# Five graph attention passes over 6250 nodes and 106250 edges

A Trainium2 kernel in raw Bass, and a series of changes to it. Each change is traced through the code, then its result is given.

`prepare` runs one block in which the sync queue streams edge features, TensorE transposes and projects them, ScalarE stores the result in `edge_gate`, and VectorE and the pool queue sort the nodes by degree and write the batch records `meta_d` and `rec_d`. Each `edge_pass` walks these records with `QS` = 4 slots: the sync queue loads `meta` and `rec`, the pool queue gathers source rows into `got`, VectorE forms logits with a running maximum, and ScalarE takes `Exp`. VectorE, helped by ScalarE in the `grand` pass, then writes the weighted rows, TensorE sums eight of them at a time into the PSUM tensors `acc`, and VectorE adds the sums to the node totals. Within a block, work on different queues is ordered by counted semaphores such as `rec_in`, `got_in`, `here`, `lg_done`, `ex_done`, `acc_done` and `batch_done`.

## The inputs

The reference program's inputs, by name, type and shape:

~~~text
x: float32 [6250, 128]
src: int32 [106250]
dst: int32 [106250]
edge_attr_128: float32 [106250, 128]
L0_gnn_Wq: float32 [128, 128]
L0_gnn_Wk: float32 [128, 128]
L0_gnn_Wv: float32 [128, 128]
L0_gnn_Wnode: float32 [128, 128]
L0_gnn_Wedge: float32 [8, 128]
L0_gnn_Wgate: float32 [8, 128]
L1_gnn_W: float32 [128, 128]
L1_gnn_att_src: float32 [4, 32]
L1_gnn_att_dst: float32 [4, 32]
L2_gnn_W_src: float32 [128, 128]
L2_gnn_W_dst: float32 [128, 128]
L2_gnn_att: float32 [4, 32]
L2_gnn_bias: float32 [128]
L2_gnn_bn_gamma: float32 [128]
L2_gnn_bn_beta: float32 [128]
L3_gnn_Wq: float32 [64, 128]
L3_gnn_bq: float32 [64]
L3_gnn_Wk: float32 [64, 128]
L3_gnn_bk: float32 [64]
L3_gnn_Wv: float32 [64, 128]
L3_gnn_bv: float32 [64]
~~~

## The kernel

This version passes the check below. Parts that the changes do not touch are left out, as marked.

~~~python
from contextlib import ExitStack
import concourse.bass as bass
from concourse import mybir
F32 = mybir.dt.float32
BF16 = mybir.dt.bfloat16
I32 = mybir.dt.int32
ALU = mybir.AluOpType
ACT = mybir.ActivationFunctionType
X_AXIS = mybir.AxisListType.X
P = 128
N = 6250
E = 106250
F = 128
T = -(-N // P)
NPAD = T * P
LAST = N - (T - 1) * P
GT = 7
NG = T // GT
SLOTS = 8
RING = 8
BATCH = 2
QS = RING // BATCH
BJ = BATCH * SLOTS
BUCKETS = 64
BLK = 250
NBLK = E // BLK
O_W = F + 8
LIST_W = 112
CAP = P * LIST_W
TILE_BASE = 64
REC = 36
FIRST_AT = BJ
MASK_AT = 20
MASKED = -3.0e38
LOWEST = -1.0e37
# ... lines 36 to 39 left out
ER = 10
E_MAIN = E // P // ER * ER
ESTEPS = E_MAIN // ER
FS = 6
E_TAIL = E - P * E_MAIN
# ... lines 45 to 49 left out
def build(nc, x, src, dst, edge_attr, w, out):
    ctx = ExitStack()
    with ctx:
        c = Core()
        c.nc = nc
        def sb(name, shape, dt=F32, where=ctx):
            return where.enter_context(nc.sbuf_tensor(name, shape, dt))
        def sem(name, where=ctx):
            return where.enter_context(nc.semaphore(name))
# ... lines 59 to 61 left out
        def dram(name, shape, dt=F32):
            return nc.dram_tensor(name, shape, dt).ap()
        c.samples_d = dram("samples_d", [1, NBLK], I32)
        c.src_pad = dram("src_pad", [E + 16], I32)
        c.src_win = dram("src_win", [E + 1, SLOTS], I32)
        c.edge_gate = dram("edge_gate", [E + SLOTS, 16])
        c.gate_win = dram("gate_win", [E + 1, SLOTS * 16])
        c.order = dram("order", [NPAD, 4], I32)
        c.meta_d = dram("meta_d", [(CAP + RING) // BATCH, BATCH * 4], I32)
        c.rec_d = dram("rec_d", [(CAP + RING) // BATCH, P, REC], I32)
# ... lines 72 to 119 left out
        def _(pool):
            nc.gpsimd.iota(c.slot[:], pattern=[[1, SLOTS]], base=0, channel_multiplier=0,
                           allow_small_or_imprecise_dtypes=True)
            nc.gpsimd.iota(c.diag[:], pattern=[[1, P]], base=0, channel_multiplier=-1,
                           allow_small_or_imprecise_dtypes=True).then_inc(iota_done, 1)
        @block.vector
        def _(dve):
            nc.vector.memset(c.ones[:], 1.0)
            nc.vector.memset(c.valid[:], 0.0)
            nc.vector.memset(c.eps[:], 1e-5)
            dve.drain()
            nc.vector.memset(c.valid[0:LAST - LAST % 32, :], 1.0)
            dve.wait_ge(iota_done, 1)
            nc.vector.tensor_scalar(c.ident[:], c.diag[:], 0.0, None, ALU.is_equal)
            dve.drain()
            nc.vector.tensor_reduce(c.valid[96:P, 0:1], c.ident[96:P, 0:LAST], X_AXIS, ALU.add)
            dve.drain()
            nc.vector.tensor_scalar(c.valid[96:P, :], c.ones[96:P, :], c.valid[96:P, 0:1], None,
                                    ALU.mult).then_inc(made, 1)
PE_DEGREES = 18
PE_COUNTS = 20
PE_TALLEST = 36
PE_BEFORE = 43
CHUNKS = 7
WIN_EVERY = 4
def prepare(c):
    nc, w, sem = c.nc, c.w, c.sem
    with ExitStack() as local:
        sb = lambda n, s, d=F32: c.sb(n, s, d, local)
        ps = lambda n, s: local.enter_context(nc.psum_tensor(n, s, F32))
# ... lines 150 to 161 left out
        tr_done, tr_copied, mm_done, res_done = sem("eg_tr"), sem("eg_copied"), sem("eg_mm"), sem("eg_res")
        res_out = [sem(f"res_out{i}") for i in range(2)]
        heads_out, heads_in, pads = sem("heads_out"), sem("heads_in"), sem("pads")
        wins, gwins, zero_done = sem("wins"), sem("gwins"), sem("zero_done")
        ea = c.edge_attr[0:P * E_MAIN, :].rearrange("(s p r) f -> s p r f", p=P, r=ER)
        eg = c.edge_gate[0:P * E_MAIN, :].rearrange("(s p r) f -> s p r f", p=P, r=ER)
        node = sb("node", [P, T])
# ... lines 169 to 176 left out
        B, CH = BUCKETS, BUCKETS * T // CHUNKS
# ... lines 178 to 204 left out
        LW = LIST_W
# ... lines 206 to 232 left out
        HI = RING // 2
# ... lines 234 to 238 left out
        maskf = rec[:].bitcast(F32)
        def res_count(i, par):
            return 16 * ((i + 1) // 2 + 1 if par == 0 else i // 2)
        with nc.Block() as block:
            @block.sync
            def _(sp):
# ... lines 245 to 251 left out
                sp.dma_start(c.src_pad[0:E].rearrange("(a b) -> a b", a=50),
                             c.src.rearrange("(a b) -> a b", a=50)).then_inc(pads, 16)
                sp.wait_ge(zero_done, 1)
                sp.dma_start(c.src_pad[E:E + 16].rearrange("(a b) -> a b", a=1), zeros_i[:]).then_inc(pads, 16)
                sp.dma_start(c.edge_gate[E:E + SLOTS, :].rearrange("(o a) b -> o (a b)", o=1), zeros[:]).then_inc(pads, 16)
                for i in range(2):
                    sp.dma_start(feat[:, i, :, :], ea[i]).then_inc(feat_in[i], 16)
                sp.wait_ge(pads, 48)
                h = E // 2
                for a, b in ((0, h), (h, E + 1)):
                    sp.dma_start(c.src_win[a:b, :], bass.AP(c.src_pad.tensor, a, [[1, b - a], [1, SLOTS]])).then_inc(wins, 16)
                at = n_win = 0
                def gate_windows(steps, end):
                    for par in range(2):
                        sp.wait_ge(res_out[par], res_count(steps, par))
                    sp.dma_start(c.gate_win[at:end, :], bass.AP(c.edge_gate.tensor, 16 * at, [[16, end - at], [1, 16 * SLOTS]])).then_inc(gwins, 16)
                    return end
                for i in range(2, ESTEPS):
                    if i >= FS:
                        sp.wait_ge(tr_done, 3 * (i - FS + 1))
                    sp.dma_start(feat[:, i % FS, :, :], ea[i]).then_inc(feat_in[i % FS], 16)
                    done = i - FS - 1
                    if done >= WIN_EVERY and done % WIN_EVERY == 0:
                        at = gate_windows(done, done * P * ER - SLOTS)
                        n_win += 1
                gate_windows(ESTEPS, E + 1)
                sp.wait_ge(wins, 32)
                sp.wait_ge(gwins, 16 * (n_win + 1))
            @block.tensor
            def _(pe):
                def degrees():
                    pe.wait_ge(mats, 1)
                    nc.tensor.matmul(pn, up1[:], c.start[:], start=True, stop=False)
                    nc.tensor.matmul(pn, up127[:], nxt[:], start=False, stop=True).then_inc(shifted, 1)
                def counts(k):
                    if k == 0:
# ... lines 288 to 291 left out
                    nc.tensor.matmul(pc[0][:, 0:CH], ones_b[:], part, start=True, stop=True)
                    nc.tensor.matmul(pc[1][:, 0:CH], below[:], part, start=True, stop=True).then_inc(counted, 1)
                def tallest():
                    pe.wait_ge(ids_done, 1)
                    nc.tensor.transpose(pt, c.deg[:], c.ident[:]).then_inc(tr, 1)
                    pe.wait_ge(dj_done, 1)
                    nc.tensor.matmul(pj, c.ones[0:T, :], dj[:].rearrange("a b t -> a (b t)"), start=True, stop=True).then_inc(bcast, 1)
                def rows_before():
                    pe.wait_ge(rows_done, 1)
                    nc.tensor.matmul(pcum, before[:], cum[:, LW // RING - 1, :], start=True, stop=True).then_inc(rows_sum, 1)
                beside = {PE_DEGREES: degrees, PE_TALLEST: tallest, PE_BEFORE: rows_before}
                pe.wait_ge(w_in, 48)
                nc.tensor.transpose(pT[0][:, 0, 0:16], w_eg[:], c.ident[0:16, 0:16])
                nc.tensor.transpose(pT[0][:, 1, 0:E_TAIL], tailf[0:E_TAIL, :], c.ident[0:E_TAIL, 0:E_TAIL]).then_inc(w_ready, 1)
                pe.wait_ge(w_t, 1)
                nc.tensor.matmul(pO[0][0:E_TAIL, 0, :], featT[:, 0, 0, 0:E_TAIL], w_egT[:], start=True, stop=True).then_inc(w_ready, 1)
                def project_step(i):
                    pe.wait_ge(tr_copied, 3 * (i + 1))
                    if i != 1:
                        pe.wait_ge(res_done, max(i, 1))
                    for r in range(ER):
                        mm = nc.tensor.matmul(pO[i % 2][:, r, :], featT[:, i % 2, r, :], w_egT[:], start=True, stop=True)
                    mm.then_inc(mm_done, 1)
                for i in range(ESTEPS):
                    pe.wait_ge(feat_in[i % FS], 16 * (i // FS + 1))
                    for q, (a, b) in enumerate(((0, 4), (4, 8), (8, ER))):
                        if i:
# ... lines 319 to 333 left out
            def _(act):
# ... lines 335 to 340 left out
                act.wait_ge(res_done, 1)
                act.dma_start(c.edge_gate[P * E_MAIN:E, :], res[0:E_TAIL, 0, 0, :]).then_inc(res_out[0], 16)
                def results(i):
                    act.wait_ge(mm_done, i + 1)
                    n = (i // 2 + (1 if i % 2 == 0 else 0))
                    if n:
                        act.wait_ge(res_out[i % 2], 16 * n)
                    nc.scalar.copy(res[:, i % 2, :, 0:8], pO[i % 2][:, :, 0:8])
                    nc.scalar.activation(res[:, i % 2, :, 8:16], pO[i % 2][:, :, 8:16], ACT.Sigmoid).then_inc(res_done, 1)
                    act.wait_ge(res_done, i + 2)
                    act.dma_start(eg[i], res[:, i % 2, :, :]).then_inc(res_out[i % 2], 16)
                for i in range(ESTEPS):
                    for q, (a, b) in enumerate(((0, 4), (4, 8), (8, ER))):
# ... lines 354 to 360 left out
                for par in range(2):
                    act.wait_ge(res_out[par], res_count(ESTEPS, par))
            @block.gpsimd
            def _(pool):
                io = dict(allow_small_or_imprecise_dtypes=True)
                nc.gpsimd.iota(node[:], pattern=[[P, T]], base=0, channel_multiplier=1, **io)
                nc.gpsimd.iota(cls_io[:], pattern=[[1, B]], base=0, channel_multiplier=0, **io)
                nc.gpsimd.iota(item[:], pattern=[[1, LW]], base=0, channel_multiplier=LW, **io).then_inc(node_done, 1)
                dst_rows = c.dst.rearrange("(b r) -> b r", r=BLK)
                for g in range(NG):
# ... lines 371 to 373 left out
                    for k in range(GT):
                        i = g * GT + k
                        pool.indirect_dma_start(out=rows[:, g % 2, k, :], out_offset=None, in_=dst_rows,
                                                in_offset=bass.IndirectOffsetOnAxis(ap=blk_i[:, i:i + 1], axis=0)).then_inc(rows_in[g % 2], 16)
                pool.wait_ge(rank_done, 1)
                with pool.Fori(0, NG) as g:
# ... lines 380 to 390 left out
                for i in range(T):
                    n = LAST if i == T - 1 else P
                    pool.indirect_dma_start(out=c.X[0:n, i, :], out_offset=None, in_=c.x,
                                            in_offset=bass.IndirectOffsetOnAxis(ap=c.ids[0:n, i:i + 1], axis=0)).then_inc(x_in, 16)
                pool.wait_ge(meta_done, 1)
                pool.dma_start(c.meta_d[0:CAP // BATCH, :].rearrange("(p w) (i c) -> p (w i) c", p=P, i=BATCH), meta[:]).then_inc(meta_out, 16)
                pool.wait_ge(meta_out, 16)
                nb = body_count(c, pool)
                def bring(b, h):
                    pool.dma_start(mrow[:, h * HI:(h + 1) * HI, :].rearrange("p i c -> p (i c)"),
                                   c.meta_d.rearrange("(a s) c -> a (s c)", s=QS // 2)[bass.ds(b * 2 + h, 1), :].to_broadcast([P, HI * 4])
                                   ).then_inc(mrow_in[h], 16)
                def windows(b, h):
                    pool.wait_ge(off_done, b * 2 + (h + 1))
                    held(c, pool)
                    for i in range(h * HI, (h + 1) * HI):
                        pool.indirect_dma_start(out=win[:, i, :], out_offset=None, in_=c.src_win,
                                                in_offset=bass.IndirectOffsetOnAxis(ap=off[:, i:i + 1], axis=0)).then_inc(win_in[h], 16)
                def put(b, h):
                    pool.wait_ge(rec_done, b * 2 + (h + 1))
                    pool.dma_start(c.rec_d.rearrange("(a s) p c -> a p s c", s=QS // 2)[bass.ds(b * 2 + h, 1), :, :, :].rearrange("o p s c -> (o p) s c"),
                                   rec[:, h * (QS // 2):(h + 1) * (QS // 2), :]).then_inc(rec_out[h], 16)
                bring(0, 0)
                bring(0, 1)
                windows(0, 0)
                with pool.Fori(0, nb) as b:
# ... lines 417 to 429 left out
            def _(dve):
                v = nc.vector
                v.memset(zeros[:], 0.0)
                v.memset(zeros_i[:], 0).then_inc(zero_done, 1)
                v.memset(c.X[:, T - 1, :], 0.0)
                v.memset(recs[:], 0)
# ... lines 436 to 556 left out
                for u in range(QS):
                    last = v.tensor_tensor_scan(cum[:, :, u], pair[:, :, u], zw[:, 0:LW // RING], 0.0, ALU.add, ALU.add)
                last.then_inc(rows_done, 1)
                dve.wait_ge(rows_sum, 1)
                m3 = meta[:, :, 3].rearrange("p (q u i) -> p q u i", u=QS, i=BATCH)
# ... lines 562 to 606 left out
def held(c, eng):
    eng.sem_inc(c.passed, 1)
def two_tiles(c, eng, word):
    both = eng.value_load(word, min_val=0, max_val=TILE_BASE * (T - 1) + T - 1)
    return [c.nc.s_assert_within(both % TILE_BASE, 0, T - 1), both // TILE_BASE]
# ... lines 612 to 617 left out
WT_W = KQ3 + F
PROJECTED = {0: (Q0, 3 * F), 1: (W1, F + 8), 2: (SRC2, 2 * F + 8), 3: (KQ3, F)}
TABLE_W = [2 * F, F + 4, F + 4, 64 + F, F + 1]
def load_weights(c):
# ... lines 622 to 630 left out
    with ExitStack() as local:
# ... lines 632 to 635 left out
        pw = local.enter_context(nc.psum_tensor("pw", [P, 8, F], F32))
        with nc.Block() as block:
            @block.sync
            def _(sp):
                for i, name in enumerate(("L0_gnn_Wq", "L0_gnn_Wv", "L0_gnn_Wk", "L0_gnn_Wnode", "L1_gnn_W")):
                    sp.dma_start(raw[:, i, :], w[name]).then_inc(w_in, 16)
                sp.dma_start(raw[0:64, 5, :], w["L3_gnn_Wk"]).then_inc(w_in, 16)
                sp.dma_start(raw[64:P, 5, :], w["L3_gnn_Wq"]).then_inc(w_in, 16)
                sp.dma_start(c.wt[:, SRC2:SRC2 + F], w["L2_gnn_W_src"]).then_inc(w_in, 16)
                sp.dma_start(c.wt[:, DST2:DST2 + F], w["L2_gnn_W_dst"]).then_inc(w_in, 16)
                n = 9
                row = lambda v: v.rearrange("(a b) -> a b", a=1)
                flat = lambda v: row(v.rearrange("h d -> (h d)"))
                for to, of in ((att1[:, 0, :], flat(w["L1_gnn_att_src"])), (att1[:, 1, :], flat(w["L1_gnn_att_dst"])),
                               (c.att2[:], flat(w["L2_gnn_att"])), (c.bias[:], row(w["L2_gnn_bias"])),
                               (c.gamma[:], row(w["L2_gnn_bn_gamma"])), (c.beta[:], row(w["L2_gnn_bn_beta"])),
                               (c.bkq[:, 0:64], row(w["L3_gnn_bk"])), (c.bkq[:, 64:F], row(w["L3_gnn_bq"]))):
                    sp.dma_start(to, of.to_broadcast(list(to.shape))).then_inc(w_in, 16)
                    n += 1
                sp.wait_ge(w_in, 16 * n)
            @block.tensor
            def _(pe):
                pe.wait_ge(w_in, 16 * 17)
                for i in range(6):
                    mm = nc.tensor.transpose(pw[:, i, :], raw[:, i, :], c.ident[:])
                mm.then_inc(turned, 1)
            @block.vector
            def _(dve):
                v = nc.vector
                dve.wait_ge(turned, 1)
                v.tensor_copy(c.wt[:, 0:5 * F].rearrange("p (a f) -> p a f", f=F), pw[:, 0:5, :])
                v.tensor_copy(c.wt[:, KQ3:KQ3 + F], pw[:, 5, :])
                v.tensor_scalar(c.att2_relu[:], c.att2[:], 0.8, None, ALU.mult)
                v.tensor_tensor(tmp[:, 0:2, :], pw[:, 4, :].unsqueeze(1).to_broadcast([P, 2, F]), att1[:], ALU.mult)
                v.tensor_tensor(tmp[:, 2, :], c.wt[:, SRC2:SRC2 + F], c.att2[:], ALU.mult)
                v.tensor_tensor(tmp[:, 3, :], c.wt[:, DST2:DST2 + F], c.att2[:], ALU.mult)
                dve.drain()
                v.tensor_reduce(dots[:].rearrange("p a h -> p (a h)"), tmp[:].rearrange("p a (h d) -> p (a h) d", h=4), X_AXIS, ALU.add)
                dve.drain()
                v.tensor_copy(c.wt[:, W1 + F:W1 + F + 8], dots[:, 0:2, :].rearrange("p a h -> p (a h)"))
                v.tensor_scalar(c.wt[:, SRC2 + F:SRC2 + F + 4], dots[:, 2, :], 0.2, None, ALU.mult)
                v.tensor_scalar(c.wt[:, DST2 + F:DST2 + F + 4], dots[:, 3, :], 0.2, None, ALU.mult)
def project(c, layer):
    nc = c.nc
    last = layer == 5
    R = 0 if last else TABLE_W[layer]
# ... lines 682 to 685 left out
    BANKS, EARLY = 5, 4
    with ExitStack() as local:
        sb = lambda n, s, d=F32: c.sb(tag + n, s, d, local)
        ps = lambda n, s: local.enter_context(nc.psum_tensor(tag + n, s, F32))
# ... lines 690 to 700 left out
        with nc.Block() as block:
            @block.gpsimd
            def _(pool):
                if last:
                    for i in range(T):
                        n = LAST if i == T - 1 else P
                        if i % GT == 0:
                            pool.wait_ge(closed, NG * (layer - 1) + i // GT + 1)
                        pool.indirect_dma_start(out=c.out, out_offset=bass.IndirectOffsetOnAxis(ap=c.ids[0:n, i:i + 1], axis=0),
                                                in_=c.X[0:n, i, :], in_offset=None).then_inc(c.y_out, 16)
                    pool.wait_ge(c.y_out, 16 * T)
                    return
                with pool.Fori(0, NG) as g:
                    G = g + NG * layer
                    nc.gpsimd.tensor_copy(c.id_st[:], c.ids[:, bass.ds(g * GT, GT)])
                    pool.drain()
                    for k in range(GT):
                        pool.wait_ge(rows_done, G * GT + (k + 2))
                        held(c, pool)
                        pool.indirect_dma_start(out=c.tab[layer], out_offset=bass.IndirectOffsetOnAxis(ap=c.id_st[:, k:k + 1], axis=0),
                                                in_=st[:, k, :], in_offset=None).then_inc(scat, 16)
                    pool.wait_ge(scat, (G + 1) * (16 * GT))
                    pool.sem_inc(stage_free, 1)
            if products:
                @block.tensor
                def _(pe):
                    def turn(G, k):
                        if k == 0:
                            pe.wait_ge(staged, G + 1)
                        if k >= 2:
                            pe.wait_ge(copied, G * GT + (k - 1))
                        nc.tensor.transpose(pX[k % 2][:, 0:F], xg[:, k, :], c.ident[:]).then_inc(turned, 1)
                    if first:
                        pe.sem_inc(mm_done, 1)
                    with pe.Fori(0, NG) as g:
                        G = g + NG * layer
                        turn(G, 0)
                        for k in range(GT):
                            if k + 1 < GT:
                                turn(G, k + 1)
                            pe.wait_ge(copied, G * GT + (k + 1))
                            pe.wait_ge(rows_done, G * GT + (1 + max(0, k - BANKS + 1)))
                            nc.tensor.matmul(pW[k % BANKS][:, 0:width], xT[:, k % 2, :], c.wt[:, col:col + width],
                                             start=True, stop=True).then_inc(mm_done, 1)
            if products or closes:
                @block.scalar
                def _(act):
# ... lines 748 to 754 left out
                    def tiles(g, a, b):
                        G = g + NG * layer
                        if not products:
                            return
                        if a == 0:
                            if closes:
                                act.wait_ge(closed, g + (NG * (layer - 1) + 1))
                                held(c, act)
                            nc.scalar.copy(xg[:], c.X[:, bass.ds(g * GT, GT), :]).then_inc(staged, 1)
                        for k in range(a, b):
                            act.wait_ge(turned, G * GT + (k + 1))
# ... lines 766 to 775 left out
            def _(dve):
# ... lines 777 to 781 left out
                def group(a, g):
                    return a[:, bass.ds(g * GT, GT), :]
                def at(a, t, n, n0=0):
                    return a[:, bass.ds(t, 1), n0:n0 + n].rearrange("p a f -> p (a f)")
                def wide(a):
                    return a[:].unsqueeze(2).to_broadcast([P, GT, F])
                def close_sums(g):
                    x = group(c.X, g)
                    if layer == 4:
# ... lines 791 to 795 left out
                        dve.drain()
                        v.tensor_reduce(var[:], tmp[:], X_AXIS, ALU.add).then_inc(summed, 1)
                        return
                    if layer == 2:
# ... lines 800 to 834 left out
                    dve.drain()
                    v.tensor_reduce(var[:], tmp[:], X_AXIS, ALU.add).then_inc(summed, 1)
                def close(g):
                    dve.wait_ge(rooted, g + (NG * (layer - 1) + 1))
# ... lines 839 to 848 left out
                def rows(g):
                    G = g + NG * layer
# ... lines 851 to 854 left out
                    for k in range(GT):
# ... lines 856 to 860 left out
                        W = pW[k % BANKS]
# ... lines 862 to 914 left out
def node_product(c):
    nc = c.nc
    with ExitStack() as local:
        ps = lambda n, s: local.enter_context(nc.psum_tensor(n, s, F32))
# ... lines 919 to 923 left out
        H, D = 8, F // 8
        with nc.Block() as block:
            @block.vector
            def _(dve):
                v = nc.vector
                o = sums_view(c, H).rearrange("p t (h d) -> p (t h) d", h=H)
                r = c.rs[:].rearrange("p t h -> p (t h)")
                v.tensor_scalar(r, o[:, :, D], 1e-30, None, ALU.max)
                dve.drain()
                v.reciprocal(r, r)
                dve.drain()
                def stage(g):
                    a, b = g * GT * H, (g + 1) * GT * H
                    v.tensor_tensor(og[:, g % 2, :, :].rearrange("p t (h d) -> p (t h) d", h=H), o[:, a:b, 0:D],
                                    r[:, a:b].unsqueeze(2).to_broadcast([P, GT * H, D]), ALU.mult).then_inc(staged, 1)
                def take(g):
                    for h, (a, b) in enumerate(((0, 4), (4, GT))):
                        x = c.X[:, g * GT + a:g * GT + b, :]
                        dve.wait_ge(mm_done, g * GT + b)
                        v.tensor_tensor(x, x, pW[(2 * g + h) % 4][:, 0:b - a, :], ALU.add).then_inc(taken, 1)
                stage(0)
                for g in range(NG):
                    if g + 1 < NG:
                        if g >= 1:
                            dve.wait_ge(turned, g * GT)
                        stage(g + 1)
                    take(g)
            @block.tensor
            def _(pe):
                def turn(n):
                    if n % GT == 0:
                        pe.wait_ge(staged, n // GT + 1)
                    if n >= 2:
                        pe.wait_ge(copied, n - 1)
                    nc.tensor.transpose(pX[n % 2][:, 0:F], og[:, n // GT % 2, n % GT, :], c.ident[:]).then_inc(turned, 1)
                turn(0)
                for n in range(T):
                    if n + 1 < T:
                        turn(n + 1)
                    pe.wait_ge(copied, n + 1)
                    half = 2 * (n // GT) + (n % GT >= 4)
                    if half >= 4:
                        pe.wait_ge(taken, half - 3)
                    nc.tensor.matmul(pW[half % 4][:, n % GT % 4, :], oT[:, n % 2, :], c.wt[:, NODE0:NODE0 + F],
                                     start=True, stop=True).then_inc(mm_done, 1)
            @block.scalar
            def _(act):
                for n in range(T):
                    act.wait_ge(turned, n + 1)
                    if n >= 2:
                        act.wait_ge(mm_done, n - 1)
                    nc.scalar.copy(oT[:, n % 2, :], pX[n % 2][:, 0:F]).then_inc(copied, 1)
def batch_statistics(c):
    nc = c.nc
    full = [P, T, F]
    with ExitStack() as local:
        mean = c.sb("mean", [P, F], F32, local)
        sd = c.sb("sd", [P, F], F32, local)
        pm = local.enter_context(nc.psum_tensor("pm", [P, F], F32))
        pv = local.enter_context(nc.psum_tensor("pv", [P, F], F32))
# ... lines 984 to 986 left out
        with nc.Block() as block:
            @block.vector
            def _(dve):
                v = nc.vector
                H, D = 4, F // 4
# ... lines 992 to 1013 left out
            def _(pe):
                def sum_nodes(to, rows, ready, done):
                    for n, (a, b) in enumerate(zip(cuts, cuts[1:])):
                        pe.wait_ge(ready, n + 1)
                        for t in range(a, b):
                            mm = nc.tensor.matmul(to[:], (c.valid if t == T - 1 else c.ones)[:], rows[:, t, :],
                                                  start=t == 0, stop=t == T - 1)
                    mm.then_inc(done, 1)
                sum_nodes(pm, c.K, rows_done, summed)
                sum_nodes(pv, flat_rows(c), squared, var_sum)
            @block.scalar
            def _(act):
                sq = flat_rows(c)
                for n, (a, b) in enumerate(zip(cuts, cuts[1:])):
                    act.wait_ge(centred, n + 1)
                    nc.scalar.activation(sq[:, a:b, :], c.K[:, a:b, :], ACT.Square).then_inc(squared, 1)
                act.wait_ge(var_sum, 1)
                nc.scalar.activation(sd[:], pv[:], ACT.Sqrt, bias=c.eps[:], scale=1.0 / N).then_inc(rooted, 1)
HEADS = {"L0": 8, "L1": 4, "L2": 4, "L3a": 4, "L3c": 1}
TABLE = {"L0": 0, "L1": 1, "L2": 2, "L3a": 3, "L3c": 4}
PASSES = ["L0", "L1", "L2", "L3a", "L3c"]
# ... lines 1035 to 1037 left out
def edge_pass(c, kind):
    nc = c.nc
    H, tab = HEADS[kind], c.tab[TABLE[kind]]
    R = TABLE_W[TABLE[kind]]
    D = F // H
# ... lines 1043 to 1045 left out
    W = 4 * F if grand else F + H + (kind == "L3c")
    C = 5 if kind == "L3c" else H
    with ExitStack() as local:
# ... lines 1049 to 1054 left out
        prod = sb("prod", [P, BJ, 64 if grand else F]) if kind in ("L0", "L2", "L3a") else None
        wrow = sb("wrow", [P, BATCH, SLOTS, W])
        lg = sb("lg", [P, QS, BJ + BATCH, C])
        ex = sb("ex", [P, QS, BJ + BATCH, C])
        wt = sb("w", [P, BJ, max(H, 4)])
        watt = sb("watt", [P, BJ])
        mx = sb("mx", [P, BATCH, H])
        mnew = sb("mnew", [P, BATCH, H])
        psum_s = sb("ps", [P, BATCH, H])
        A = sb("A", [P, W]) if grand else None
        collapse = sb("col", [P, W]) if grand else None
        rS = sb("rS", [P, H])
        acc = [local.enter_context(nc.psum_tensor(tag + f"acc{i}", [P, 512], F32)) for i in range(BATCH)]
# ... lines 1068 to 1075 left out
        O = flat_rows(c) if grand else sums_view(c, H, 1 if kind == "L3c" else 0)
# ... lines 1077 to 1080 left out
        with nc.Block() as block:
            @block.gpsimd
            def _(pool):
                nc.gpsimd.memset(got[:, QS // 2:QS, :, :], 0.0)
            @block.vector
            def _(dve):
                v = nc.vector
                v.memset(got[:, 0:QS // 2, :, :], 0.0)
                if kind == "L3c":
                    v.memset(lg[:], 0.0)
                if kind in ("L0", "L3c"):
                    v.memset(c.O[:], 0.0)
                if kind not in ("L1", "L2"):
                    v.memset(c.M[:, :, m0:m0 + H], LOWEST)
                if grand:
                    v.memset(c.S[:], 0.0)
                    v.memset(A[:], 0.0)
        with nc.Block() as block:
            @block.sync
            def _(sp):
                nb = body_count(c, sp)
                def fill(b, q):
                    s = b * QS + q
                    sp.wait_ge(batch_done, (b + nb * n_pass) * QS + (q + 1))
                    if grand:
                        held(c, sp)
                        sp.wait_ge(act_w_done, b * RING + (q + 1) * BATCH)
                    sp.dma_start(meta[:, q, :], c.meta_d[bass.ds(s, 1), :]).then_inc(rec_in[q], 16)
                    sp.dma_start(rec[:, q, :], c.rec_d[bass.ds(s, 1), :, :].rearrange("o p c -> (o p) c")).then_inc(rec_in[q], 16)
                    if kind == "L3c":
                        sp.dma_start(raw[:, q, :, :].rearrange("p j h -> p (j h)"),
                                     c.logit_d[bass.ds(s, 1), :, :].rearrange("o p c -> (o p) c")).then_inc(raw_in[q], 16)
                def arrived(b, q):
                    sp.wait_ge(rec_in[q], (b + nb * n_pass) * 32 + 32)
                    held(c, sp)
                    gathers = sp.value_load(meta[0:1, q, 3:4], min_val=1, max_val=CAP * SLOTS)
                    sp.wait_ge(got_in[q], (gathers + (b + 1) * BATCH) * 16 if kind == "L0" else gathers * 16)
                    sp.sem_inc(here, 1)
                for q in range(QS):
                    fill(0, q)
# ... lines 1121 to 1130 left out
            def _(pool):
                nb = body_count(c, pool)
                with pool.Fori(0, nb) as b:
                    for q in range(QS):
                        pool.wait_ge(rec_in[q], (b + nb * n_pass) * 32 + 32)
                        held(c, pool)
                        for i in range(BATCH):
                            used = pool.value_load(meta[0:1, q, 4 * i + 1:4 * i + 2], min_val=0, max_val=SLOTS)
                            if kind == "L0":
                                pool.indirect_dma_start(out=gate[:, q, i * SLOTS:(i + 1) * SLOTS, :].rearrange("p j h -> p (j h)"),
                                                        out_offset=None, in_=c.gate_win,
                                                        in_offset=bass.IndirectOffsetOnAxis(ap=rec[:, q, FIRST_AT + i:FIRST_AT + i + 1], axis=0)
                                                        ).then_inc(got_in[q], 16)
                            for j in range(i * SLOTS, (i + 1) * SLOTS):
                                with pool.If(used > j - i * SLOTS):
                                    pool.indirect_dma_start(out=got[:, q, j, :], out_offset=None, in_=tab,
                                                            in_offset=bass.IndirectOffsetOnAxis(ap=rec[:, q, j:j + 1], axis=0)).then_inc(got_in[q], 16)
            @block.scalar
            def _(act):
# ... lines 1150 to 1154 left out
                with act.Fori(0, nb) as b:
                    for q in range(QS):
                        if kind == "L2":
                            act.wait_ge(z_done, b * QS + (q + 1))
                            nc.scalar.activation(prod[:], prod[:], ACT.Relu).then_inc(relu_done, 1)
                        if kind == "L3a":
                            act.wait_ge(raw_done, b * QS + (q + 1))
                            act.dma_start(c.logit_d[bass.ds(b * QS + q, 1), :, :].rearrange("o p c -> (o p) c"),
                                          raw[:, q, :, :].rearrange("p j h -> p (j h)")).then_inc(raw_out[q], 16)
                        act.wait_ge(lg_done, (b + nb * n_pass) * QS + (q + 1))
                        nc.scalar.activation(ex[:, q, :, :], lg[:, q, :, :], ACT.Exp).then_inc(ex_done, 1)
                        if grand:
                            act.wait_ge(ex_done, (b + nb * n_pass) * QS + (q + 1))
                            for i in range(BATCH):
                                act.wait_ge(taken, (b + nb * n_pass) * RING + (i + 1 + q * BATCH))
                                held(c, act)
                                for j in range(SLOTS):
                                    for h in range(H - on_act, H):
                                        at_j = i * SLOTS + j
                                        done = nc.scalar.mul(wrow[:, i, j, h * F:(h + 1) * F], got[:, q, at_j, rows_at:rows_at + F],
                                                             ex[:, q, at_j, h:h + 1])
                                done.then_inc(act_w_done, 1)
                if kind == "L3a":
                    for q in range(QS):
# ... lines 1179 to 1181 left out
            def _(pe):
                if n_pass == 0:
                    pe.sem_inc(acc_done, RING)
                nb = body_count(c, pe)
                with pe.Fori(0, nb) as b:
                    for u in range(RING):
                        pe.wait_ge(taken, (b + nb * n_pass) * RING + (u + 1))
                        pe.wait_ge(w_done, (b + nb * n_pass) * RING + (u + 1))
                        if grand:
                            pe.wait_ge(act_w_done, b * RING + (RING + u + 1))
                        for j in range(SLOTS):
                            mm = nc.tensor.matmul(acc[u % BATCH][:, 0:W], c.ident[:], wrow[:, u % BATCH, j, :],
                                                  start=(j == 0), stop=(j == SLOTS - 1))
                        mm.then_inc(acc_done, 1)
            @block.vector
            def _(dve):
# ... lines 1198 to 1202 left out
                tiles = {}
                def at(a, q, i, n, n0=0):
                    return a[:, bass.ds(tiles[q][i], 1), n0:n0 + n].rearrange("p a f -> p (a f)")
                def over(ap, n=SLOTS):
                    return ap.unsqueeze(1).to_broadcast([ap.shape[0], n, ap.shape[1]])
                def item(i):
                    return slice(i * SLOTS, (i + 1) * SLOTS)
                def arrive(b, q):
                    dve.wait_ge(rec_in[q], (b + nb * n_pass) * 32 + 32)
                    if kind == "L3c":
                        dve.wait_ge(raw_in[q], b * 16 + 16)
                    if kind == "L3a":
                        dve.wait_ge(raw_out[q], b * 16 + 16)
                    held(c, dve)
                    tiles[q] = two_tiles(c, dve, meta[0:1, q, 7:8])
                    dve.wait_ge(here, (b + nb * n_pass) * QS + (q + 1))
                def logits(b, q):
                    l = lg[:, q, 0:BJ, m0:m0 + H]
                    mask = maskf[:, q, MASK_AT:MASK_AT + BJ]
                    wide = mask.unsqueeze(2).to_broadcast([P, BJ, H])
                    G = got[:, q, :, :]
                    if kind == "L0":
                        for i in range(BATCH):
                            v.tensor_tensor(prod[:, item(i), :], G[:, item(i), 0:F], over(at(c.K, q, i, F)), ALU.mult)
                        dve.drain()
                        v.tensor_reduce(l, prod[:].rearrange("p j (h d) -> p j h d", h=H), X_AXIS, ALU.add)
                        dve.drain()
# ... lines 1230 to 1240 left out
                        v.tensor_tensor(l, l, wide, ALU.add)
                    elif kind == "L2":
                        dve.wait_ge(relu_done, b * QS + (q + 1))
                        v.tensor_tensor(prod[:], prod[:], over(c.att2_relu[:], BJ), ALU.mult)
                        for i in range(BATCH):
                            v.tensor_tensor(wt[:, item(i), :], G[:, item(i), F:F + 4], over(at(c.adst, q, i, 4)), ALU.add)
                        dve.drain()
                        v.tensor_reduce(l, prod[:].rearrange("p j (h d) -> p j h d", h=H), X_AXIS, ALU.add)
                        v.tensor_tensor(wt[:], wt[:], wide, ALU.add)
                        dve.drain()
                        v.tensor_tensor(l, l, wt[:], ALU.add)
                    elif kind == "L3a":
                        for i in range(BATCH):
                            v.tensor_tensor(prod[:, item(i), :], G[:, item(i), 0:64], over(at(c.K, q, i, 64)), ALU.mult)
                        dve.drain()
                        v.tensor_reduce(l, prod[:].rearrange("p j (h d) -> p j h d", h=H), X_AXIS, ALU.add)
                        dve.drain()
# ... lines 1258 to 1268 left out
                    for i in range(BATCH):
                        M = at(c.M, q, i, H, m0)
# ... lines 1271 to 1274 left out
                        if i == BATCH - 1:
                            last.then_inc(lg_done, 1)
                        dve.drain()
                        v.tensor_copy(M, mnew[:, i, :])
                        if i < BATCH - 1:
                            dve.drain()
                def weights(b, q):
                    dve.wait_ge(ex_done, (b + nb * n_pass) * QS + (q + 1))
                    held(c, dve)
                    e = ex[:, q, 0:BJ, m0:m0 + H]
                    if kind == "L0":
                        v.tensor_tensor(wt[:], e, gate[:, q, :, 8:16], ALU.mult)
                        dve.drain()
                    if kind == "L3c":
                        for i in range(BATCH):
                            v.tensor_tensor(wt[:, item(i), :], ex[:, q, item(i), 0:4], over(at(c.rs, q, i, 4)), ALU.mult)
                        dve.drain()
                        v.tensor_reduce(watt[:], wt[:], X_AXIS, ALU.add)
                        dve.drain()
                        v.tensor_tensor(watt[:], watt[:], ex[:, q, 0:BJ, 4], ALU.mult)
                        dve.drain()
                    if grand:
                        v.tensor_reduce(psum_s[:], e.rearrange("p (i j) h -> p i h j", i=BATCH), X_AXIS, ALU.add)
                def weigh(b, q, i):
                    x = got[:, q, item(i), rows_at:rows_at + F]
                    to = wrow[:, i, :, :]
                    ei = ex[:, q, item(i), m0:m0 + H]
                    if grand:
                        n = H - on_act
                        v.tensor_tensor(to[:, :, 0:n * F].rearrange("p j (h f) -> p j h f", h=n), x.unsqueeze(2).to_broadcast([P, SLOTS, n, F]),
                                        ei[:, :, 0:n].unsqueeze(3).to_broadcast([P, SLOTS, n, F]), ALU.mult).then_inc(w_done, 1)
                        s = at(c.S, q, i, H)
                        v.tensor_tensor(s, s, ex[:, q, BJ + i, :], ALU.mult)
                        dve.drain()
                        v.tensor_tensor(s, s, psum_s[:, i, :], ALU.add)
                        dve.drain()
                    elif kind == "L3c":
                        v.tensor_copy(to[:, :, F], ex[:, q, item(i), 4])
                        v.tensor_copy(to[:, :, F + 1], watt[:, item(i)])
                        v.tensor_tensor(to[:, :, 0:F], x, watt[:, item(i)].unsqueeze(2).to_broadcast([P, SLOTS, F]),
                                        ALU.mult).then_inc(w_done, 1)
# ... lines 1316 to 1321 left out
                def release():
                    dve.drain().then_inc(batch_done, 1)
                def add_up(b, q, i, after=None):
                    corr = ex[:, q, BJ + i, m0:m0 + H]
                    if grand:
                        o, n = A[:].rearrange("p (h d) -> p h d", h=H), F
                        v.tensor_scalar(rS[:], at(c.S, q, i, H), 1e-16, float(H), ALU.add, ALU.mult)
# ... lines 1329 to 1334 left out
                    if grand:
                        v.reciprocal(rS[:], rS[:])
                    dve.wait_ge(acc_done, (b + nb * n_pass) * RING + (RING + q * BATCH + i + 1))
                    v.tensor_tensor(o, o, acc[i][:, 0:W].rearrange("p (h d) -> p h d", h=H), ALU.add).then_inc(taken, 1)
                    if i == 0 or grand:
# ... lines 1340 to 1350 left out
                    v.tensor_reduce(at(O, q, i, F), collapse[:].rearrange("p (h f) -> p f h", h=H), X_AXIS, ALU.add)
                    dve.drain()
                def add_rows(b, q):
                    for i in range(BATCH):
                        last = v.tensor_tensor(prod[:, item(i), :], got[:, q, item(i), 0:F], over(at(c.K, q, i, F)), ALU.add)
                    last.then_inc(z_done, 1)
                def finish(b, q, again=True):
                    weights(b, q)
# ... lines 1359 to 1394 left out
_INS = ("x", "src", "dst", "edge_attr_128")
def kernel(**inputs):
# ... lines 1397 to 1401 left out
    for name in inputs:
        a = np.ascontiguousarray(inputs[name])
        arrays["in_" + name] = a
        aps[name] = nc.dram_tensor("in_" + name, a.shape, mybir.dt.from_np(a.dtype), kind="ExternalInput").ap()
    out = nc.dram_tensor("out_x", (N, F), F32, kind="ExternalOutput").ap()
# ... lines 1407 to 1410 left out
~~~

## The check

Each version is built for the chip and then run in the instruction-level simulator with its race detector on. The run must end, and the outputs must be finite and agree with the reference within bounds. A version can fail by a data race (a PSUM bank conflict among them), a semaphore race, a deadlock, NaN or inf, wrong values, a read of memory that it has not written, or a refusal by the build. The simulator fills memory that was never written with NaN and refuses most reads of bytes that still belong to an earlier tile.

## Change 1, to the kernel above

~~~diff
--- before.py
+++ after.py
@@ -410,6 +410,7 @@
                     pool.wait_ge(rec_done, b * 2 + (h + 1))
                     pool.dma_start(c.rec_d.rearrange("(a s) p c -> a p s c", s=QS // 2)[bass.ds(b * 2 + h, 1), :, :, :].rearrange("o p s c -> (o p) s c"),
                                    rec[:, h * (QS // 2):(h + 1) * (QS // 2), :]).then_inc(rec_out[h], 16)
+                pool.wait_ge(wins, 1)
                 bring(0, 0)
                 bring(0, 1)
                 windows(0, 0)
~~~

The change makes the pool queue in `prepare` wait for `wins` to reach 1 before its first `bring` and `windows` calls. Two things are to be checked: whether both `src_win` DMAs, which each add 16 to `wins`, have landed before `windows` gathers from `src_win`, and whether a wait at 1 on `wins` has one definite meaning with both DMAs in flight.

The sync queue writes `src_win` in two halves, rows 0 to 53124 and rows 53125 to 106250, by two DMAs issued one after the other, each with `.then_inc(wins, 16)` and no wait between them. Both have landed when `wins` is 32, the number in `sp.wait_ge(wins, 32)`. The new line asks for 1. The Trainium skill's DMA page says that up to 16 engines finish independently, that the SP sequencer adds the counts of unused engines at once, and that only the full 16 means all data landed. So the wait alone does not keep `windows(0, 0)` from gathering from `src_win` while rows of both halves are still unwritten.

For the second place, both DMAs are in flight on the one semaphore, and the page says that completion is not first in, first out per issuing engine. The first count on `wins` may come from the lower half or from the upper half, and either meets the target 1. The wait therefore stands for neither transfer, and `pool.wait_ge(wins, 1)` is a semaphore race.

Verdict: it fails with a semaphore race.

Result: the version failed with a semaphore race.

~~~text
SemaphoreRace: Pool (I-4134) waits for semaphore $143 wins >= 1, which can be met by SP (I-96) (incremented it to 16) and also by SP (I-97) (incremented it to 32): on hardware the wait may pass after either.
~~~

## Change 2, to the kernel above

This one passes the check and is taken as given; a later change starts from it.

~~~diff
--- before.py
+++ after.py
@@ -63,9 +63,7 @@
             return nc.dram_tensor(name, shape, dt).ap()
         c.samples_d = dram("samples_d", [1, NBLK], I32)
         c.src_pad = dram("src_pad", [E + 16], I32)
-        c.src_win = dram("src_win", [E + 1, SLOTS], I32)
         c.edge_gate = dram("edge_gate", [E + SLOTS, 16])
-        c.gate_win = dram("gate_win", [E + 1, SLOTS * 16])
         c.order = dram("order", [NPAD, 4], I32)
         c.meta_d = dram("meta_d", [(CAP + RING) // BATCH, BATCH * 4], I32)
         c.rec_d = dram("rec_d", [(CAP + RING) // BATCH, P, REC], I32)
@@ -141,7 +139,6 @@
 PE_TALLEST = 36
 PE_BEFORE = 43
 CHUNKS = 7
-WIN_EVERY = 4
 def prepare(c):
     nc, w, sem = c.nc, c.w, c.sem
     with ExitStack() as local:
@@ -257,26 +254,11 @@
                 for i in range(2):
                     sp.dma_start(feat[:, i, :, :], ea[i]).then_inc(feat_in[i], 16)
                 sp.wait_ge(pads, 48)
-                h = E // 2
-                for a, b in ((0, h), (h, E + 1)):
-                    sp.dma_start(c.src_win[a:b, :], bass.AP(c.src_pad.tensor, a, [[1, b - a], [1, SLOTS]])).then_inc(wins, 16)
-                at = n_win = 0
-                def gate_windows(steps, end):
-                    for par in range(2):
-                        sp.wait_ge(res_out[par], res_count(steps, par))
-                    sp.dma_start(c.gate_win[at:end, :], bass.AP(c.edge_gate.tensor, 16 * at, [[16, end - at], [1, 16 * SLOTS]])).then_inc(gwins, 16)
-                    return end
+                sp.sem_inc(wins, 1)
                 for i in range(2, ESTEPS):
                     if i >= FS:
                         sp.wait_ge(tr_done, 3 * (i - FS + 1))
                     sp.dma_start(feat[:, i % FS, :, :], ea[i]).then_inc(feat_in[i % FS], 16)
-                    done = i - FS - 1
-                    if done >= WIN_EVERY and done % WIN_EVERY == 0:
-                        at = gate_windows(done, done * P * ER - SLOTS)
-                        n_win += 1
-                gate_windows(ESTEPS, E + 1)
-                sp.wait_ge(wins, 32)
-                sp.wait_ge(gwins, 16 * (n_win + 1))
             @block.tensor
             def _(pe):
                 def degrees():
@@ -404,12 +386,13 @@
                     pool.wait_ge(off_done, b * 2 + (h + 1))
                     held(c, pool)
                     for i in range(h * HI, (h + 1) * HI):
-                        pool.indirect_dma_start(out=win[:, i, :], out_offset=None, in_=c.src_win,
+                        pool.indirect_dma_start(out=win[:, i, :], out_offset=None, in_=c.src_pad.rearrange("(a b) -> a b", b=1),
                                                 in_offset=bass.IndirectOffsetOnAxis(ap=off[:, i:i + 1], axis=0)).then_inc(win_in[h], 16)
                 def put(b, h):
                     pool.wait_ge(rec_done, b * 2 + (h + 1))
                     pool.dma_start(c.rec_d.rearrange("(a s) p c -> a p s c", s=QS // 2)[bass.ds(b * 2 + h, 1), :, :, :].rearrange("o p s c -> (o p) s c"),
                                    rec[:, h * (QS // 2):(h + 1) * (QS // 2), :]).then_inc(rec_out[h], 16)
+                pool.wait_ge(wins, 1)
                 bring(0, 0)
                 bring(0, 1)
                 windows(0, 0)
@@ -1138,7 +1121,7 @@
                             used = pool.value_load(meta[0:1, q, 4 * i + 1:4 * i + 2], min_val=0, max_val=SLOTS)
                             if kind == "L0":
                                 pool.indirect_dma_start(out=gate[:, q, i * SLOTS:(i + 1) * SLOTS, :].rearrange("p j h -> p (j h)"),
-                                                        out_offset=None, in_=c.gate_win,
+                                                        out_offset=None, in_=c.edge_gate,
                                                         in_offset=bass.IndirectOffsetOnAxis(ap=rec[:, q, FIRST_AT + i:FIRST_AT + i + 1], axis=0)
                                                         ).then_inc(got_in[q], 16)
                             for j in range(i * SLOTS, (i + 1) * SLOTS):
~~~

## Change 3, on top of change 2

~~~diff
--- before.py
+++ after.py
@@ -159,7 +159,7 @@
         tr_done, tr_copied, mm_done, res_done = sem("eg_tr"), sem("eg_copied"), sem("eg_mm"), sem("eg_res")
         res_out = [sem(f"res_out{i}") for i in range(2)]
         heads_out, heads_in, pads = sem("heads_out"), sem("heads_in"), sem("pads")
-        wins, gwins, zero_done = sem("wins"), sem("gwins"), sem("zero_done")
+        wins, zero_done = sem("wins"), sem("zero_done")
         ea = c.edge_attr[0:P * E_MAIN, :].rearrange("(s p r) f -> s p r f", p=P, r=ER)
         eg = c.edge_gate[0:P * E_MAIN, :].rearrange("(s p r) f -> s p r f", p=P, r=ER)
         node = sb("node", [P, T])
@@ -392,7 +392,6 @@
                     pool.wait_ge(rec_done, b * 2 + (h + 1))
                     pool.dma_start(c.rec_d.rearrange("(a s) p c -> a p s c", s=QS // 2)[bass.ds(b * 2 + h, 1), :, :, :].rearrange("o p s c -> (o p) s c"),
                                    rec[:, h * (QS // 2):(h + 1) * (QS // 2), :]).then_inc(rec_out[h], 16)
-                pool.wait_ge(wins, 1)
                 bring(0, 0)
                 bring(0, 1)
                 windows(0, 0)
~~~

The change removes the pool queue's wait on `wins` before the first `bring`, and the declaration of `gwins`. Two things are to be checked: whether some other chain of waits orders the three `pads` DMAs, two of which write `src_pad`, before the gathers in `windows`, and whether the remaining code is correct with no use of `gwins` and no waiter on `wins`.

Three DMAs add 16 each to `pads`, and `sp.wait_ge(pads, 48)` stands before the sync queue issues the feature loads for steps 2 to 82. TensorE enters step 43 through `pe.wait_ge(feat_in[i % FS], 16 * (i // FS + 1))`, here `feat_in[1]` at 128, which step 43's own load completes. `beside` files `rows_before` under `PE_BEFORE`, 43; q ends at 2 and r at 9, so among TensorE's printed loop variables 43 can only be a value of i. `rows_before` raises `rows_sum`, and VectorE passes `dve.wait_ge(rows_sum, 1)` before it takes `m3`, column 3 of `meta`. The pool queue waits for `meta_done` before it copies the whole of `meta`, so `meta_done`, raised in a line left out, has to follow the write of column 3. The pool queue then waits for `meta_out`, and only then reaches `bring(0, 0)` and `windows(0, 0)`. The writes of `src_pad` thus precede the gathers.

`gwins` counted the window copies, which the version it starts from no longer issues, so its declaration served nothing. `sp.sem_inc(wins, 1)` remains; an increment holds back no queue. `edge_gate` does not rest on `wins`: its padding is within the 48, and ScalarE ends with its waits on `res_out`, before the L0 block.

Verdict: it passes the check.

Result: the version passed the check.

## Change 4, on top of change 3

~~~diff
--- before.py
+++ after.py
@@ -392,6 +392,7 @@
                     pool.wait_ge(rec_done, b * 2 + (h + 1))
                     pool.dma_start(c.rec_d.rearrange("(a s) p c -> a p s c", s=QS // 2)[bass.ds(b * 2 + h, 1), :, :, :].rearrange("o p s c -> (o p) s c"),
                                    rec[:, h * (QS // 2):(h + 1) * (QS // 2), :]).then_inc(rec_out[h], 16)
+                pool.wait_ge(wins, 1)
                 bring(0, 0)
                 bring(0, 1)
                 windows(0, 0)
@@ -1095,8 +1096,7 @@
                 def arrived(b, q):
                     sp.wait_ge(rec_in[q], (b + nb * n_pass) * 32 + 32)
                     held(c, sp)
-                    gathers = sp.value_load(meta[0:1, q, 3:4], min_val=1, max_val=CAP * SLOTS)
-                    sp.wait_ge(got_in[q], (gathers + (b + 1) * BATCH) * 16 if kind == "L0" else gathers * 16)
+                    sp.wait_ge(got_in[q], (b + 1) * (BATCH * 16) * (2 if kind == "L0" else 1))
                     sp.sem_inc(here, 1)
                 for q in range(QS):
                     fill(0, q)
~~~

The change restores the pool's wait on `wins` and replaces the `got_in` target loaded from `meta` with a fixed count per batch. Two things are to be checked: whether the fixed target covers every gather issued into slot `q` before `here` is incremented, and whether that target is always reached when `used` may be as low as 0.

In L0 the pool queue issues into slot `q`, for each batch, 2 gathers of `gate` and one gather of `got` per used slot, up to 2 × 8 = 16. That is at most 18 gathers and 288 counts on `got_in[q]`, issued with no wait between them. The new target in trip 0 is 1 × 32 × 2 = 64, four gathers' worth. With 106250 / 6250 = 17 edges per node on average, batches with all slots used occur. For them 64 is passed with 14 gathers uncounted, and the DMA page says that transfers in flight on one semaphore fill each other's counts. The first four or later ones can meet the wait; `sp.sem_inc(here, 1)` then releases VectorE to read rows still moving. This is a semaphore race on `got_in[q]`.

Nor does the fixed target follow `used`: in trip 0 of L0 it needs two used slots, and with fewer the count would stay below 64 and the sync queue would stall before `here`. That second fault needs an almost empty batch; a filled batch already breaks at the wait itself. The restored `pool.wait_ge(wins, 1)` is met by the one `sp.sem_inc(wins, 1)`.

Verdict: it fails with a semaphore race.

Result: the version failed with a semaphore race.

~~~text
SemaphoreRace: SP (I-5330) waits for semaphore $177 L0_got0 >= 64, which can be met by Pool (I-5462) (incremented it to 16), Pool (I-5467) (incremented it to 32), Pool (I-5474) (incremented it to 48), Pool (I-5481) (incremented it to 64) and also by Pool (I-5563) (incremented it to 240), Pool (I-5570) (incremented it to 256), Pool (I-5577) (incremented it to 272), Pool (I-5584) (incremented it to 288): on hardware the wait may pass after either.
~~~
